# A change to a kernel

A Trainium2 kernel in raw Bass. Each change is traced through the code before it is run; then its result is given, and at the end why.

## The inputs

From the reference program:

~~~python
kernel_name = 'mk_gnn_resnorm_d1_gnn_r8_579c97'
_drawn_inputs = setup_inputs
def setup_inputs(seed: int=0):
    np.random.seed(seed)
    _w = jnp.asarray
    def _rec_inputs():
        import jax
        import jax.numpy as jnp
        _gk = jax.random.key(seed)
        x = -0.0001006 + 1 * jax.random.normal(jax.random.fold_in(_gk, 1), (6250, 96), jnp.float32)
        _s = jax.random.randint(jax.random.fold_in(_gk, 2), (50000,), 0, 6250, jnp.int32)
        _d = jax.random.randint(jax.random.fold_in(_gk, 3), (50000,), 0, 6250, jnp.int32)
        _loop = jnp.arange(6250, dtype=jnp.int32)
        src = jnp.concatenate([_s, _d, _loop])
        dst = jnp.concatenate([_d, _s, _loop])
        _o = jnp.argsort(dst, stable=True)
        src = src[_o]
        dst = dst[_o]
        return (x, src, dst)
    x, src, dst = _rec_inputs()
    def _L0_gnn_setup():
        import jax, jax.numpy as jnp
        import numpy as np
        N_NODES = 6250
        N_EDGES = 100000
        D_MODEL = 96
        HEADS = 4
        key = jax.random.key(seed)
        ks = jax.random.split(key, 6)
        scale = 1.0 / np.sqrt(D_MODEL)
        return {'embeds': jax.random.normal(ks[0], (N_NODES, D_MODEL), dtype=jnp.float32), 'qW': jax.random.normal(ks[1], (D_MODEL, D_MODEL), dtype=jnp.float32) * scale, 'kW': jax.random.normal(ks[2], (D_MODEL, D_MODEL), dtype=jnp.float32) * scale, 'vW': jax.random.normal(ks[3], (D_MODEL, D_MODEL), dtype=jnp.float32) * scale, 'rows': jax.random.randint(ks[4], (N_EDGES,), 0, N_NODES, dtype=jnp.int32), 'cols': jax.random.randint(ks[5], (N_EDGES,), 0, N_NODES, dtype=jnp.int32)}
    _L0_gnn_all = _L0_gnn_setup()
    _L0_gnn_in = {k: v for k, v in _L0_gnn_all.items() if k in ('qW', 'kW', 'vW')}
    del _L0_gnn_all
    return {'x': x, 'src': src, 'dst': dst, 'L0_gnn_qW': _L0_gnn_in['qW'], 'L0_gnn_kW': _L0_gnn_in['kW'], 'L0_gnn_vW': _L0_gnn_in['vW']}
def setup_inputs(seed=0):
    import zlib
    import numpy as np
    out = dict(_drawn_inputs(seed))
    spreads = {}
    factors = {}
    for name, (base, spread) in spreads.items():
        noise = np.random.default_rng([zlib.crc32(name.encode()), seed]).standard_normal(out[name].shape)
        drawn = base * np.exp(spread * noise) if base else spread * noise
        out[name] = jnp.asarray(drawn.astype(out[name].dtype))
    for name, factor in factors.items():
        out[name] = (out[name] * factor).astype(out[name].dtype)
    return out
~~~

## The kernel

This version passes the check below. Parts that the changes do not touch are left out, as marked.

~~~python
import concourse.bass as bass
from concourse import mybir
from contextlib import ExitStack
def gnn(nc, x, src, dst, qW, kW, vW, out):
    f32, i32, u16 = mybir.dt.float32, mybir.dt.int32, mybir.dt.uint16
    f16, bf16 = mybir.dt.float16, mybir.dt.bfloat16
    ALU = mybir.AluOpType
    ACT = mybir.ActivationFunctionType
    AX = mybir.AxisListType
    P = 128
    N, D = x.shape
    E = src.shape[0]
    HEADS = 4
    DH = D // HEADS
    NB = (N + P - 1) // P
    LASTB = N - (NB - 1) * P
    EP, EC = 125, E // 125
    assert EP * EC == E
    RW = D + HEADS
    U = 5
    R = 8
    SU = 10
    KD = 4
    L = 2
    LS = (3, 4, 4, 4, 4)
    Y = 6
    GC = [140, 110, 130, 160, 160, 150]
    G = len(GC)
    assert sum(GC) == EC and all(c % SU == 0 for c in GC)
    PAD = NB * (P - 1)
    TS, GT, left = [], [], 0
    for g, c in enumerate(GC):
        held = EP * c + left
# ... lines 34 to 39 left out
    PAIRS = -(-NB // 2)
    assert PAIRS % U == 0
    MT = 2 * PAIRS
    GT.append(MT + alone)
    XC = PAD // P + U
    GW = [t + XC for t in GT[:-1]] + GT[-1:]
    NCH = -(-max(TS) // P)
    IW = P * NCH + 1
    assert XC <= min(GT) and max(GW) <= 3 * P and NCH <= 4
    H = SU
    GK = [c // H for c in GC]
    ROUNDS = [[(k, min(k + 10, K)) for k in range(0, K, 10)] for K in GK]
    TV0 = [sum(len(r) for r in ROUNDS[:g]) for g in range(G + 1)]
    KMAX = max(GK)
    C0 = [sum(GC[:g]) for g in range(G + 1)]
    V0 = [c // SU for c in C0]
    B0 = [sum(GT[:g]) // U for g in range(G + 1)]
    T0 = [b * U for b in B0]
    NT, NBT = T0[G], B0[G]
    NG = NBT - PAIRS // U
    MB = B0[G - 1]
    CMAX, TMAX = max(GC), max(TS)
    assert TMAX + 1 <= 512 and P * TMAX < 1 << 16 and IW >= max(GW)
    PC = 7
    NPC = NB // PC
    assert NPC * PC == NB
    PLAN = []
    def gathered(n):
        if not isinstance(n, int) or n >= MB + MT // U:
            return n - PAIRS // U
        return n if n < MB else MB + (n - MB) // 2
    def last_use(k):
        if k < MB:
            return k
        return MB + 2 * (k - MB) + 1 if k < MB + PAIRS // U else k + PAIRS // U
    def plan_iters(m, count, units=()):
        units = list(units) + [()] * (count - len(units))
        PLAN.append(("iters", m, 0, units))
        return m + count
    def plan_last(m):
        looped = max(m, MB + MT // U + 1)
        PLAN.append(("iters", m, 0, [()] * (looped - m)))
        reps = max(0, NBT - L - looped) // R
        PLAN.append(("loop", looped, reps))
        PLAN.append(("iters", looped + reps * R, 0, [()] * (NBT + 2 - looped - reps * R)))
    def shares(count, parts):
        return [count * k // parts for k in range(parts + 1)]
    def plan():
        def rank(g):
            return ([f"mark{i}" for i in range(4)] + [f"tally{r}" for r in range(len(ROUNDS[g]))]
                    + ["pair0", "pair1", "pair2", "pay", "count", "base0", "base1", "bounds"]
                    + [f"sel{i}" for i in range(7)] + ["table", "tree", "own"])
# ... lines 92 to 125 left out
    kv_dram = nc.dram_tensor("kv_table", [NB * P, 2 * D], f32).ap()
    with ExitStack() as ctx:
        def sb(name, shape, dt):
            return ctx.enter_context(nc.sbuf_tensor(name, shape, dt))
        def pb(name, shape, dt):
            return ctx.enter_context(nc.psum_tensor(name, shape, dt))
        def sem(name):
            return ctx.enter_context(nc.semaphore(name))
        iota_i = sb("iota_i", [P, IW], i32)
        iota_f = sb("iota_f", [P, IW], f32)
        iota_s = sb("iota_s", [P, P, SU], f16)
        pos_h = sb("pos_h", [EP, GC[0]], f16)
        iota_u = sb("iota_u", [P, NB], u16)
        part_i = sb("part_i", [P, 1], i32)
        part_f = sb("part_f", [P, 1], f32)
        ident_f = sb("ident_f", [P, P], f32)
        iota_t = sb("iota_t", [P, P, U], bf16)
        ident_bf = sb("ident_bf", [P, P], bf16)
        tri_h = sb("tri_h", [P, P], f16)
        ones_h = sb("ones_h", [P, P], f16)
        last_p = sb("last_p", [P, 1], f32)
        weigh_h = sb("weigh_h", [P, P], f16)
        rows_f = sb("rows_f", [P, 4], f32)
        times_f = sb("times_f", [P, 4], f32)
        plus_f = sb("plus_f", [P, 4], f32)
        ident_h = sb("ident_h", [P, P], f16)
        w_all = sb("w_all", [D, 3 * D], f32)
        xlast = sb("xlast", [P, D], f32)
        qt = sb("qt", [P, NB, D], f32)
        acc = sb("acc", [P, NB, RW], f32)
        src_i = sb("src_i", [EP, EC], i32)
        dst_i = sb("dst_i", [EP, EC], i32)
        tmp_i = sb("tmp_i", [EP, CMAX], i32)
        bin_u = sb("bin_u", [EP, CMAX], u16)
        pay_a = sb("pay_a", [EP, EC], f16)
        pay_b = sb("pay_b", [EP, EC], f16)
        pos_p = sb("pos_p", [EP, EC], f16)
        pos_t = sb("pos_t", [EP, EC], f32)
        rank_u = sb("rank_u", [EP, CMAX], u16)
        same_u = sb("same_u", [EP, CMAX], u16)
        steps_m = sb("steps_m", [P, max(NB * CMAX, 2 * NPC * PC * D)], f16)
        place_m = sb("place_m", [EP, max(14 * CMAX, 6 * P * SU)], u16)
        kst_m = sb("kst_m", [EP, NB * (KMAX + 2)], f16)
        kb_m = sb("kb_m", [EP, NB * (KMAX + 2)], u16)
        cnt_f = sb("cnt_f", [EP, NB], f32)
        cnt = sb("cnt", [EP, NB], f16)
        step_i = sb("step_i", [EP, NB], i32)
        step_lo = sb("step_lo", [EP, NB], i32)
        need_i = sb("need_i", [P, NB], i32)
        need = sb("need", [P, NB], f32)
        whole_i = sb("whole_i", [P, NB], i32)
        whole = sb("whole", [P, NB], f32)
        rest_i = sb("rest_i", [P, NB], i32)
        rest = sb("rest", [P, NB], f32)
        ends = sb("ends", [P, 4, NB], f32)
# ... lines 181 to 183 left out
        extra = sb("extra", [P, 1], f32)
        coef = sb("coef", [NB, 4], f16)
        after = sb("after", [NB, IW], f16)
        wafter = sb("wafter", [NB, max(GW)], f16)
        where = sb("where", [P, NCH], f32)
        whose = sb("whose", [P, NCH], f32)
        choice = sb("choice", [P, NCH, max(GW)], f16)
        broken = sb("broken", [P, NCH, NB], f16)
        goes_on = sb("goes_on", [NB, P * NCH], f16)
        dif = sb("dif", [P, 2, P * NCH], f16)
        turned = sb("turned", [P, 2, NCH, P], f16)
        part = sb("part", [NB, 2, P], f16)
        over = sb("over", [P, 2, XC], f16)
        over_b = sb("over_b", [1, XC], f16)
        firstp = sb("firstp", [P, NB], f32)
        endp = sb("endp", [P, NB], f32)
        LW = P * SU
        lhs_m = place_m[:, 0:6 * LW].bitcast(f16)
        lhs_1 = lhs_m[:, 0:2 * LW].rearrange("p (i q c) -> p i q c", i=2, c=SU)
        lhs_a = lhs_m[:, 2 * LW:4 * LW].rearrange("p (i q c) -> p i q c", i=2, c=SU)
        lhs_b = lhs_m[:, 4 * LW:6 * LW].rearrange("p (i q c) -> p i q c", i=2, c=SU)
        theta = steps_m[0:EP, 0:2 * SU * (TMAX + 1)].rearrange("p (i c t) -> p i c t", i=2, c=SU)
        cum_a = sb("cum_a", [P, max(TMAX + 1, max(GT))], f32)
        cum_b = sb("cum_b", [P, TMAX + 1], f32)
        bits_a = sb("bits_a", [P, max(GT)], i32)
        bits_b = sb("bits_b", [P, max(GT)], i32)
        spread_f = cum_a
        flip = sb("flip", [EP, CMAX], i32)
        dst_s = sb("dst_s", [P, NG * U], i32)
        loc_s = sb("loc_s", [P, NT], bf16)
        blk_s = sb("blk_s", [1, NT], i32)
        kv = sb("kv", [P, R, U, 2 * D], f32)
        ohb = sb("ohb", [P, 4, P, U], bf16)
        onehT = sb("onehT", [P, 2, U * P], f32)
        oneh = sb("oneh", [P, 2, U, P], f32)
        T1 = TS[0] + 1
        iota_d = oneh[:, :, :, :].rearrange("p i u n -> p (i u n)").bitcast(f16)[:, 0:T1 * KD]
        iota_d = iota_d.rearrange("p (t c) -> p t c", c=KD)
        theta_d = onehT[0:EP, :, :].rearrange("p i n -> p (i n)").bitcast(f16)[:, 0:2 * T1 * KD]
        theta_d = theta_d.rearrange("p (i t c) -> p i t c", i=2, c=KD)
        prod = sb("prod", [P, 2, U * D], f32)
# ... lines 225 to 237 left out
        CH = PC * D
        stg = kv_m[:, 0:3 * 3 * CH].rearrange("p (i b d) -> p i b d", i=3, d=3 * D)
        xc = acc_m[:, 0:4 * CH].rearrange("p (i b d) -> p i b d", i=4, d=D)
        xT = [acc_m[0:D, 4 * CH + i * PC * P:4 * CH + (i + 1) * PC * P].rearrange("p (b n) -> p b n", n=P)
              for i in range(2)]
        def end_bufs(memory, first):
            return [memory[:, i * CH:(i + 1) * CH].rearrange("p (b d) -> p b d", d=D)
                    for i in range(first, first + NPC)]
        xe = end_bufs(steps_m[:, 0:2 * NPC * CH].bitcast(f32), 0)
        yout = end_bufs(kv_m, 0)
        PARTS = [(0, 1), (1, 3), (3, 5), (5, NPC)]
        HALF = 4
        ps_a = pb("ps_a", [P, 512], f32)
        ps_b = pb("ps_b", [P, 512], f32)
        ps_t = [pb(f"ps_t{i}", [P, 512], f32) for i in range(2)]
        ps_q = [pb(f"ps_q{i}", [P, 512], f32) for i in range(2)]
        ps_r = [pb(f"ps_r{i}", [P, 512], f32) for i in range(2)]
        ps_p = ps_r + ps_t
        ps_last = [ps_r[(NBT - 1) % R % 2]] + ps_q + ps_t
        s_x = [sem(f"s_x{i}") for i in range(4)]
        s_xe = [sem(f"s_xe{i}") for i in range(NPC)]
        s_two = sem("s_two")
        s_xl = sem("s_xl")
        s_w = sem("s_w")
        s_src = [sem("s_src0"), sem("s_src1")]
        s_dst = sem("s_dst")
# ... lines 264 to 285 left out
        s_lhs_a = sem("s_lhs_a")
        s_lhs = sem("s_lhs")
# ... lines 288 to 290 left out
        s_bin = sem("s_bin")
# ... lines 292 to 298 left out
        s_cum = sem("s_cum")
# ... lines 300 to 325 left out
        def wait(eng, s, v):
            if not (isinstance(v, int) and v <= 0):
                eng.wait_ge(s, v)
        def follow(eng, tiles, unit, pieces):
            for what in PLAN:
# ... lines 331 to 335 left out
                elif what[0] == "iters":
                    _, m0, g, units = what
                    for k, vs in enumerate(units):
                        late = eng is nc.tensor
                        sorts = [(g, v - late, (v - late) % 2) for v in vs if V0[g] <= v - late < V0[g + 1]]
                        tiles(m0 + k, (m0 + k) % R, sorts if unit else ())
                elif what[2]:
                    _, m0, reps = what
# ... lines 344 to 346 left out
        def sort_stretch(eng, unit, g, v0, v1):
            if not unit:
                return
            a = min(v1, v0 + 2)
            b = a + max(0, v1 - 1 - a) // 2 * 2
            for v in range(v0, a):
                unit(g, v, v % 2)
            if b > a:
                with eng.Fori(a, b - 1, 2) as i:
                    for k in range(2):
                        unit(g, i + k, (a + k) % 2)
            for v in range(b, v1):
                unit(g, v, v % 2)
        def there(n):
            return not isinstance(n, int) or 0 <= n < NBT
        def blocks_of(engine, n):
            return nc.values_load_multi_w_load_instructions(
                blk_s[0:1, bass.ds(n * U, U)], engines=[engine], min_val=0, max_val=NB - 1,
                skip_runtime_bounds_check_because="clamped when the table is made")[1]
        block = ctx.enter_context(nc.Block())
        @block.sync
        def _(sp):
            def load_x(i, to, slot_sem):
                n = PC if i < NPC - 1 else PC - 1
                sp.dma_start(to[:, 0:n, :],
                             x[i * PC * P:(i * PC + n) * P, :].rearrange("(b p) d -> p b d", p=P)).then_inc(slot_sem, 16)
            src_rows = src.rearrange("(p c) -> p c", c=EC)
            sp.dma_start(src_i[:, 0:GC[0]], src_rows[:, 0:GC[0]]).then_inc(s_src[0], 16)
            load_x(0, xc[:, 0], s_x[0])
            for i, w in enumerate((qW, kW, vW)):
                sp.dma_start(w_all[:, i * D:(i + 1) * D], w).then_inc(s_w, 16)
            load_x(1, xc[:, 1], s_x[1])
            sp.dma_start(dst_i[:, :], dst.rearrange("(p c) -> p c", c=EC)).then_inc(s_dst, 16)
            for i in (2, 3):
                load_x(i, xc[:, i], s_x[i])
            sp.wait_ge(s_xpad, 1)
            sp.dma_start(xlast[0:LASTB, :], x[(NB - 1) * P:N, :]).then_inc(s_xl, 16)
            sp.dma_start(src_i[:, GC[0]:EC], src_rows[:, GC[0]:EC]).then_inc(s_src[1], 16)
            kv_rows = kv_dram.rearrange("(i b p) d -> i p b d", p=P, b=PC)
            for i in range(NPC):
# ... lines 387 to 390 left out
                sp.dma_start(kv_rows[i], stg[:, i % 3, :, D:3 * D]).then_inc(s_kvst[i % 3], 16)
            sp.wait_ge(s_bin, V0[G])
            for i in range(NPC):
                load_x(i, xe[i], s_xe[i])
# ... lines 395 to 406 left out
        def _(pool):
# ... lines 408 to 416 left out
            def copy_q(i):
                pool.wait_ge(s_prjc, PC * (i + 1))
                nc.gpsimd.tensor_copy(qt[:, i * PC:(i + 1) * PC, :], stg[:, i % 3, :, 0:D]).then_inc(s_qi, 1)
# ... lines 420 to 426 left out
            for g in range(G):
                pool.wait_ge(s_sorted, g + 1)
                for n in range(B0[g], B0[g + 1] if g < G - 1 else NG):
# ... lines 430 to 435 left out
                    for u in range(U):
# ... lines 437 to 439 left out
                        ).then_inc(s_kv[nm], 16)
            pool.wait_ge(s_bin, V0[G])
            for i in range(NPC):
                pool.wait_ge(s_den, 1 if i == 0 else 2)
                wait(pool, s_two, i)
                y = acc[:, i * PC:(i + 1) * PC, 0:D].rearrange("p b (h d) -> p b h d", h=HEADS)
                nc.gpsimd.tensor_tensor(y, y, den[:, i * PC:(i + 1) * PC, :].unsqueeze(3)
                                        .to_broadcast([P, PC, HEADS, DH]), ALU.mult).then_inc(s_div, 1)
        @block.tensor
        def _(pe):
            def transpose_x(i):
                pe.wait_ge(s_x[i % 4], 16 * (i // 4 + 1))
                if i == 0:
                    pe.wait_ge(s_const, 1)
                if i == NPC - 1:
                    pe.wait_ge(s_xl, 16)
                for h, (a, b) in enumerate(((0, 4), (4, PC))):
                    wait(pe, s_xtc, 2 * i + h - 1)
                    for j in range(a, b):
                        xb = xlast[:, :] if i * PC + j == NB - 1 else xc[:, i % 4, j, :]
                        last = nc.tensor.transpose(ps_q[h][0:D, (j - a) * P:(j - a + 1) * P], xb, ident_f[:, :])
                    last.then_inc(s_xt, 1)
            def project(i):
                for j in range(PC):
                    b = i * PC + j
                    if j == 0 or j == 4:
                        pe.wait_ge(s_xtc, 2 * i + 1 + (j == 4))
                    if j == 0 and i == 0:
                        pe.wait_ge(s_w, 48)
                    wait(pe, s_prjc, b - 3)
                    nc.tensor.matmul(ps_p[b % 4][:, 0:3 * D], xT[i % 2][:, j, :], w_all[:, :],
                                     start=True, stop=True).then_inc(s_prj, 1)
            def tally(g, r):
                C, K = GC[g], GK[g]
# ... lines 474 to 476 left out
                if r == 0:
                    pe.wait_ge(s_mark, g + 1)
                    wait(pe, s_sorted, g)
                if r >= 2:
                    pe.wait_ge(s_tev, TV0[g] + r - 1)
                for j in range(H):
                    last = nc.tensor.matmul(ps[0:EP, 0:NB * (b - a)], ident_h[0:EP, 0:EP],
                                            marks[:, :, j * K + a:j * K + b], start=j == 0, stop=j == H - 1)
                last.then_inc(s_tally, 1)
            def count(g):
                pe.wait_ge(s_cnt, g + 1)
                nc.tensor.matmul(ps_a[:, 0:NB], tri_h[0:EP, :], cnt[:, :], start=True, stop=True)
                nc.tensor.matmul(ps_a[:, 64:64 + NB], ones_h[0:EP, :], cnt[:, :],
                                 start=True, stop=True).then_inc(s_pre, 1)
            def table(g):
                w = GW[g] if g < G - 1 else alone
                pe.wait_ge(s_after, g + 1)
                nc.tensor.matmul(ps_a[:, 0:w], weigh_h[0:NB, :], wafter[:, 0:w], start=True, stop=g == 0)
                if g:
                    nc.tensor.matmul(ps_a[:, 0:XC], ones_h[0:1, :], over_b[0:1, :], start=False, stop=True)
                for k in range(NCH):
                    for i in range(2):
                        last = nc.tensor.matmul(ps_a[:, 480 + 2 * k:482 + 2 * k], after[:, k * P + i:(k + 1) * P + i],
                                                coef[:, 2 * i:2 * i + 2], start=i == 0, stop=i == 1)
                last.then_inc(s_tab, 1)
            def turn(g):
                if g:
                    pe.wait_ge(s_choose, g + 1)
                    pe.wait_ge(s_part, g)
                for i, ps in enumerate((ps_a, ps_b)):
                    pe.wait_ge(s_dif, 2 * g + i + 1)
                    for k in range(NCH):
                        to = ps[:, k * P:(k + 1) * P]
                        last = nc.tensor.matmul(to, dif[:, i, k * P:(k + 1) * P], ident_h[:, :],
                                                start=True, stop=g == 0)
                        if g:
                            last = nc.tensor.matmul(to, goes_on[:, k * P:(k + 1) * P], part[:, i, :],
                                                    start=False, stop=True)
                    last.then_inc(s_turn, 1)
            def pick(g):
                w, parts = GW[g], [(k, min(P, TS[g] - k * P)) for k in range(-(-TS[g] // P))]
                pe.wait_ge(s_choose, g + 1)
                for i, ps in enumerate((ps_a, ps_b)):
                    pe.wait_ge(s_turned, 2 * g + i + 1)
                    for k, n in parts:
                        last = nc.tensor.matmul(ps[:, 0:w], turned[0:n, i, k, :], choice[0:n, k, 0:w],
                                                start=k == 0, stop=g == 0 and k == len(parts) - 1)
                    if g:
                        at = 0 if g < G - 1 else MT
                        last = nc.tensor.matmul(ps[:, at:at + XC], ident_h[:, :], over[:, i, :], start=False, stop=True)
                    if g < G - 1:
                        for k, n in parts:
                            last = nc.tensor.matmul(ps[0:NB, 3 * P:4 * P], broken[0:n, k, :], turned[0:n, i, k, :],
                                                    start=k == 0, stop=k == len(parts) - 1)
                    last.then_inc(s_pick, 1)
            def unit(g, v, vm):
                w = TS[g] + 1
                first = isinstance(v, int) and v == V0[g]
                last = isinstance(v, int) and v == V0[g + 1] - 1
                if first:
                    pe.wait_ge(s_blk, g + 1)
                pe.wait_ge(s_theta, v + 1)
                for ps, lhs, s_made in ((ps_a, lhs_a, s_lhs_a), (ps_b, lhs_b, s_lhs)):
                    pe.wait_ge(s_made, v + 1)
                    for j in range(SU):
                        steps = theta_d[:, vm, :, j] if g == 0 and j < KD else theta[:, vm, j, 0:w]
                        mm = nc.tensor.matmul(ps[:, 0:w], lhs[:, vm, :, j], steps,
                                              start=first and j == 0, stop=last and j == SU - 1)
                    if last and ps is ps_a:
                        mm.then_inc(s_half, 1)
                mm.then_inc(s_bin, 1)
            def tiles(m, mm, sorts):
                n, nm = m + 1, (mm + 1) % R
                if there(n):
                    blks = blocks_of(mybir.EngineType.PE, n)
                    if isinstance(n, int) and n == 0:
                        pe.wait_ge(s_qi, NPC)
                    pe.wait_ge(s_oneT, n + 1)
                    wait(pe, s_prod, n - 1)
                    for u in range(U):
                        last = nc.tensor.matmul(ps_q[nm % 2][:, u * D:(u + 1) * D],
                                                onehT[:, nm % 2, u * P:(u + 1) * P],
                                                qt[:, bass.ds(blks[u], 1), :].rearrange("p a d -> p (a d)"),
                                                start=True, stop=True)
                    last.then_inc(s_q, 1)
                n, nm = m - 1, (mm - 1) % R
                if there(n):
                    pe.wait_ge(s_wv, n + 1)
                    pe.wait_ge(s_onf, n + 1)
                    wait(pe, s_acc, U * (n - 1))
                    for u in range(U):
                        final = isinstance(n, int) and n == NBT - 1
                        to = ps_last[u][:, 0:RW] if final else ps_r[nm % 2][:, u * RW:(u + 1) * RW]
                        last = nc.tensor.matmul(to, oneh[:, nm % 2, u, :], wv[:, nm % 2, u, :],
                                                start=True, stop=True)
                        if final:
                            last.then_inc(s_last, 1)
                    if not final:
                        last.then_inc(s_res, 1)
                n, nm = m + 2, (mm + 2) % R
                if there(n):
                    pe.wait_ge(s_one, n + 1)
                    wait(pe, s_oneT, n - 1)
                    for u in range(U):
                        last = nc.tensor.transpose(ps_t[nm % 2][:, u * P // 2:(u + 1) * P // 2].bitcast(bf16),
                                                   ohb[:, nm % 4, :, u], ident_bf[:, :])
                    last.then_inc(s_ot, 1)
                for sort in sorts:
                    unit(*sort)
# ... lines 586 to 588 left out
        def _(act):
            act.wait_ge(s_ramp, 1)
            nc.scalar.activation(iota_s[:, :, :], iota_f[:, 0:P].unsqueeze(2).to_broadcast([P, P, SU]), ACT.Copy)
            nc.scalar.activation(iota_d, iota_f[:, 0:T1].unsqueeze(2).to_broadcast([P, T1, KD]), ACT.Copy)
            nc.scalar.activation(iota_t[:, :, :], iota_f[:, 1:P + 1].unsqueeze(2).to_broadcast([P, P, U]),
                                 ACT.Copy).then_inc(s_wide, 1)
            def copy_xt(i):
                for h, (a, b) in enumerate(((0, 4), (4, PC))):
                    act.wait_ge(s_xt, 2 * i + h + 1)
                    wait(act, s_prj, (i - 2) * PC + b)
                    nc.scalar.activation(xT[i % 2][:, a:b, :].rearrange("p b n -> p (b n)"),
                                         ps_q[h][0:D, 0:(b - a) * P], ACT.Copy).then_inc(s_xtc, 1)
            def project(i):
                if i >= 3:
                    act.wait_ge(s_qi, i - 2)
                    act.wait_ge(s_kvst[i % 3], 16 * (i // 3))
                for j in range(PC):
                    b = i * PC + j
                    act.wait_ge(s_prj, b + 1)
                    nc.scalar.activation(stg[:, i % 3, j, :], ps_p[b % 4][:, 0:3 * D],
                                         ACT.Copy).then_inc(s_prjc, 1)
            def unit(g, v, vm, halves=(0, 1)):
                if isinstance(v, int) and v == V0[g]:
                    act.wait_ge(s_pos, g + 1)
                if 0 in halves:
                    wait(act, s_bin, v - 1)
                    act.sem_inc(s_past, 1)
                w = TS[g] + 1
                for j in range(KD if g == 0 else 0, SU):
                    if j * 2 // SU in halves:
                        last = nc.scalar.activation(theta[:, vm, j, 0:w], iota_f[0:EP, 0:w], ACT.Sign, scale=-1.0,
                                                    bias=pos_t[:, bass.ds(v * SU + j, 1)])
                if 1 in halves:
                    last.then_inc(s_theta, 1)
            def tally(g, r):
                K = GK[g]
                a, b = ROUNDS[g][r]
                if r == 0:
                    wait(act, s_pos, g)
                act.wait_ge(s_tally, TV0[g] + r + 1)
                kst = kst_m[:, 0:NB * (K + 2)].rearrange("p (b k) -> p b k", b=NB)
                nc.scalar.activation(kst[:, :, 2 + a:2 + b],
                                     (ps_a, ps_b)[r % 2][0:EP, 0:NB * (b - a)].rearrange("p (b k) -> p b k", b=NB),
                                     ACT.Copy).then_inc(s_tev, 1)
            def lower(g):
                w = TS[g] + 1
                act.wait_ge(s_half, g + 1)
                wait(act, s_sorted, g)
                nc.scalar.activation(cum_a[:, 0:w], ps_a[:, 0:w], ACT.Copy).then_inc(s_cum, 1)
                act.wait_ge(s_bin, V0[g + 1])
                nc.scalar.activation(cum_b[:, 0:w], ps_b[:, 0:w], ACT.Copy).then_inc(s_cum, 1)
            def turn(g):
                wait(act, s_pick, 2 * g)
                for i, ps in enumerate((ps_a, ps_b)):
                    act.wait_ge(s_turn, 2 * g + i + 1)
                    nc.scalar.activation(turned[:, i, :, :], ps[:, 0:P * NCH].rearrange("p (k n) -> p k n", n=P),
                                         ACT.Copy).then_inc(s_turned, 1)
            def tiles(m, mm, sorts):
                if sorts:
                    unit(*sorts[0], halves=(0,))
                n, nm = m, mm
                if there(n):
                    act.wait_ge(s_clip, n + 1)
                    nc.scalar.activation(wv[:, nm % 2, :, D:RW],
                                         clipped[:, nm % 2, :].rearrange("p (u h) -> p u h", h=HEADS),
                                         ACT.Exp).then_inc(s_exp, 1)
                n, nm = m + 2, (mm + 2) % R
                if there(n):
                    wait(act, s_q, n - 1)
                    act.wait_ge(s_ot, n + 1)
                    nc.scalar.activation(onehT[:, nm % 2, :], ps_t[nm % 2][:, 0:U * P // 2].bitcast(bf16),
                                         ACT.Copy).then_inc(s_oneT, 1)
                n, nm = m + 1, (mm + 1) % R
                if there(n):
                    wait(act, s_res, n - 1)
                    act.wait_ge(s_one, n + 1)
                    nc.scalar.activation(oneh[:, nm % 2, :, :], ohb[:, nm % 4, :, :].rearrange("p n u -> p u n"),
                                         ACT.Copy).then_inc(s_onf, 1)
                if sorts:
                    unit(*sorts[0], halves=(1,))
                for sort in sorts[1:]:
                    unit(*sort)
            follow(act, tiles, unit, {"lift": copy_xt, "project": project, "lower": lower, "turn": turn,
                                      **{f"tally{r}": lambda g, r=r: tally(g, r) for r in range(max(len(r) for r in ROUNDS))}})
            act.wait_ge(s_wv, NBT)
            def root(j):
                a, b = PARTS[j][0] * PC, PARTS[j][1] * PC
                act.wait_ge(s_var, j + 1)
                nc.scalar.activation(std[:, a:b], var[:, a:b], ACT.Sqrt).then_inc(s_std, 1)
            root(0)
            for j, (a, b) in enumerate(PARTS):
                act.wait_ge(s_inv, j + 1)
                for i in range(a, min(b, NPC - 1)):
                    for k in range(PC if i < NPC - 2 else HALF):
# ... lines 683 to 689 left out
        def _(dve):
            own = [0]
            def link(ins):
                own[0] += 1
                ins.then_inc(s_own, 1)
                dve.wait_ge(s_own, own[0])
# ... lines 696 to 710 left out
            def group_views(g):
                C, K = GC[g], GK[g]
                return (C, steps_m[0:EP, 0:NB * C].rearrange("p (b c) -> p b c", b=NB),
                        place_m[:, 0:14 * C].rearrange("p (b c) -> p b c", c=C),
                        kst_m[:, 0:NB * (K + 2)].rearrange("p (b k) -> p b k", b=NB),
                        kb_m[:, 0:NB * (K + 2)].rearrange("p (b k) -> p b k", b=NB))
            def mark(g, i):
                C, c0, c1 = GC[g], C0[g], C0[g + 1]
                s, t = src_i[:, c0:c1], tmp_i[:, 0:C]
                steps = group_views(g)[1]
                if i == 0:
                    if g < 2:
                        dve.wait_ge(s_src[g], 16)
                    link(nc.vector.tensor_scalar(t, s, 7, None, ALU.logical_shift_right))
                    link(nc.vector.tensor_copy(bin_u[:, 0:C], t))
                    link(nc.vector.tensor_scalar(flip[:, 0:C], s, 7, 1, ALU.logical_shift_right, ALU.bitwise_and))
                    link(nc.vector.tensor_scalar(flip[:, 0:C], flip[:, 0:C], float(P - 1), None, ALU.mult))
                for b in range(NB * i // 4, NB * (i + 1) // 4):
                    last = nc.vector.tensor_scalar(steps[:, b, :], bin_u[:, 0:C], float(b), None, ALU.is_equal)
                if i == 3:
                    last.then_inc(s_mark, 1)
            def pay(g):
                C, c0, c1 = GC[g], C0[g], C0[g + 1]
                s, d, t = src_i[:, c0:c1], dst_i[:, c0:c1], tmp_i[:, 0:C]
                if g == 0:
                    dve.wait_ge(s_dst, 16)
                link(nc.vector.tensor_scalar(s, s, P - 1, 3, ALU.bitwise_and, ALU.logical_shift_left))
                link(nc.vector.tensor_scalar(t, d, 10, None, ALU.logical_shift_right))
                link(nc.vector.scalar_tensor_tensor(pay_a[:, c0:c1], s, 8.0, t, ALU.add, ALU.add))
                link(nc.vector.tensor_scalar(t, d, 1023, None, ALU.bitwise_and))
                link(nc.vector.tensor_copy(pay_b[:, c0:c1], t))
                if g == 0:
                    for held in (pay_a, pay_b):
                        twice = held[:, c0:c1].rearrange("p (v c) -> p v c", c=SU)[:, :, 0:KD]
                        link(nc.vector.tensor_scalar(twice, twice, 2.0, None, ALU.mult))
            def pair(g, i):
                C, K = GC[g], GK[g]
                if i == 0:
                    link(nc.vector.tensor_scalar(rank_u[:, 0:K], bin_u[:, 0:K], 0.0, None, ALU.mult))
                for d in range(1 + 3 * i, 4 + 3 * i):
                    to = rank_u if d == 1 else same_u
                    link(nc.vector.tensor_tensor(to[:, d * K:C], bin_u[:, d * K:C], bin_u[:, 0:C - d * K],
                                                 ALU.is_equal))
                    if d > 1:
                        link(nc.vector.tensor_tensor(rank_u[:, d * K:C], rank_u[:, d * K:C], same_u[:, d * K:C],
                                                     ALU.add))
            def count(g):
                K = GK[g]
# ... lines 759 to 814 left out
            def table(g):
# ... lines 816 to 833 left out
                elif g < G - 1:
                    nc.vector.scalar_tensor_tensor(extra[:, :], wlast, float(-GT[g]), extra[:, :], ALU.add, ALU.add)
                nc.vector.tensor_scalar(whose[:, :], to[:, :, 1], float(-P * 8), None, ALU.add).then_inc(s_blk, 1)
                dve.wait_ge(s_blk, g + 1)
            def in_turns(a):
                return a.rearrange("p (q h r) -> p q h r", h=2, r=U)
            def by_half(a):
                return a.rearrange("p (q r h) -> p q h r", h=2, r=U)
# ... lines 842 to 855 left out
            def base(g, i):
                K = GK[g]
                n = 4 if K > 20 else 2
                for q in range(n * i // 2, n * (i + 1) // 2):
                    b0, b1 = NB * q // n, NB * (q + 1) // n
                    a, b = b0 * (K + 2), b1 * (K + 2)
                    link(nc.vector.tensor_tensor_scan(kb_m[:, a:b], kst_m[:, a:b], kst_m[:, a:b],
                                                      0.0 if b0 == 0 else endp[0:EP, b0 - 1:b0], ALU.add, ALU.max))
            def select(g, i):
                C, steps, pl, _, kb = group_views(g)
                K, n = GK[g], NB // 7
                bs = slice(n * i, n * (i + 1))
                to = pl[:, 0:n, :] if i == 0 else pl[:, n:2 * n, :]
                link(nc.vector.tensor_tensor(to.rearrange("p b (j k) -> p b j k", k=K),
                                             steps[:, bs, :].rearrange("p b (j k) -> p b j k", k=K),
                                             kb[:, bs, 1:K + 1].unsqueeze(2).to_broadcast([EP, n, H, K]), ALU.mult))
                if i:
                    link(nc.vector.tensor_tensor(pl[:, 0:n, :], pl[:, 0:n, :], pl[:, n:2 * n, :], ALU.add))
            def tree(g):
                C, _, pl, _, _ = group_views(g)
                for n, h in ((7, 3), (4, 2), (2, 1)):
                    link(nc.vector.tensor_tensor(pl[:, 0:h, :], pl[:, 0:h, :], pl[:, n - h:n, :], ALU.add))
            def own_position(g):
                C, _, pl, _, _ = group_views(g)
                c0, c1 = C0[g], C0[g + 1]
                t, s = tmp_i[:, 0:C], src_i[:, c0:c1]
                link(nc.vector.tensor_tensor(t, pl[:, 0, :], rank_u[:, 0:C], ALU.add))
                link(nc.vector.scalar_tensor_tensor(s, t, P - 1, flip[:, 0:C], ALU.bitwise_and, ALU.bitwise_xor))
                link(nc.vector.tensor_copy(pos_p[:, c0:c1], s))
                link(nc.vector.tensor_scalar(t, t, 7, None, ALU.logical_shift_right))
                if g == 0:
                    link(nc.vector.tensor_scalar(pos_h[:, :], t, 0.5, None, ALU.add))
                nc.vector.tensor_scalar(pos_t[:, c0:c1], t, 0.5, None, ALU.add).then_inc(s_pos, 1)
                dve.wait_ge(s_pos, g + 1)
            def unit(g, v, vm, between=lambda i: None):
                if isinstance(v, int) and v == 0:
                    dve.wait_ge(s_wide, 1)
                wait(dve, s_bin, v - 1)
                cols = bass.ds(v * SU, SU)
                def spread(a):
                    return a[:, cols].unsqueeze(1).to_broadcast([EP, P, SU])
                if g == 0:
                    nc.vector.tensor_tensor(theta_d[:, vm, :, :], iota_d[0:EP, :, :],
                                            pos_h[:, cols].unsqueeze(1).to_broadcast([EP, T1, SU])[:, :, 0:KD],
                                            ALU.is_le)
                wait(dve, s_lhs, v - 1)
                nc.vector.tensor_tensor(lhs_1[:, vm, :, :], iota_s[0:EP, :, :], spread(pos_p),
                                        ALU.is_equal).then_inc(s_one_lhs, 1)
                between(0)
                dve.wait_ge(s_one_lhs, v + 1)
                nc.vector.tensor_tensor(lhs_a[:, vm, :, :], lhs_1[:, vm, :, :], spread(pay_a),
                                        ALU.mult).then_inc(s_lhs_a, 1)
                between(1)
                nc.vector.tensor_tensor(lhs_b[:, vm, :, :], lhs_1[:, vm, :, :], spread(pay_b),
                                        ALU.mult).then_inc(s_lhs, 1)
            def differ(g):
                T = TS[g]
                if g == 0:
                    dve.wait_ge(s_zero, 1)
                for i, cum in enumerate((cum_a, cum_b)):
                    dve.wait_ge(s_cum, 2 * g + i + 1)
                    nc.vector.tensor_tensor(dif[:, i, 0:T], cum[:, 0:T], cum[:, 1:T + 1],
                                            ALU.subtract).then_inc(s_dif, 1)
            def pick(g):
                T, t0 = GT[g], T0[g]
                to = loc_s[:, t0:t0 + T]
                a, b, pad = bits_a[:, 0:T], bits_b[:, 0:T], spread_f[:, 0:T]
                dve.wait_ge(s_pick, 2 * g + 1)
                link(nc.vector.tensor_copy(a, ps_a[:, 0:T]))
                at = iota_i[:, 0:T]
                link(nc.vector.tensor_scalar(at, a, 4, None, ALU.logical_shift_right))
                nc.vector.tensor_scalar(pad, at, 0.0, part_f[:, 0:1], ALU.is_equal, ALU.mult)
                nc.vector.tensor_copy(to, at)
                nc.vector.tensor_scalar(a, a, 14, 9, ALU.bitwise_and, ALU.logical_shift_left)
                dve.wait_ge(s_pick, 2 * g + 2)
# ... lines 931 to 949 left out
            coming = {}
            def tiles(m, mm, sorts):
                def add_up(u):
                    n, nm = m - 2, (mm - 2) % R
                    if there(n):
                        wait(dve, s_acc, n * U + u)
                        from_ps = ps_r[nm % 2][:, u * RW:(u + 1) * RW]
                        if isinstance(n, int) and n == NBT - 1:
                            dve.wait_ge(s_last, u + 1)
                            from_ps = ps_last[u][:, 0:RW]
                        at = acc[:, bass.ds(blks[u], 1), :].rearrange("p a d -> p (a d)")
                        nc.vector.tensor_tensor(at, at, from_ps, ALU.add).then_inc(s_acc, 1)
                def build():
                    n, nm = m + 2, (mm + 2) % R
                    if there(n):
                        wait(dve, s_ot, n - 3)
                        wait(dve, s_onf, n - 3)
                        nc.vector.tensor_tensor(ohb[:, nm % 4, :, :], iota_t[:, :, :],
                                                loc_s[:, bass.ds(n * U, U)].unsqueeze(1).to_broadcast([P, P, U]),
                                                ALU.is_equal).then_inc(s_one, 1)
                def multiply():
                    n, nm = m, mm
                    if there(n):
                        k, km = gathered(n), (gathered(n) if isinstance(n, int) else nm - PAIRS // U) % R
                        dve.wait_ge(s_kv[km], (k - km) * (16 * U // R) + 16 * U)
                        dve.wait_ge(s_q, n + 1)
                        nc.vector.tensor_tensor(prod[:, nm % 2, :].rearrange("p (u d) -> p u d", u=U),
                                                ps_q[nm % 2][:, 0:U * D].rearrange("p (u d) -> p u d", u=U),
                                                kv[:, km, :, 0:D], ALU.mult).then_inc(s_prod, 1)
                def weigh():
                    n, nm = m - 1, (mm - 1) % R
                    if there(n):
                        km = (gathered(n) if isinstance(n, int) else nm - PAIRS // U) % R
                        dve.wait_ge(s_exp, n + 1)
                        nc.vector.tensor_tensor(
                            wv[:, nm % 2, :, 0:D].rearrange("p u (h d) -> p u h d", h=HEADS),
                            kv[:, km, :, D:2 * D].rearrange("p u (h d) -> p u h d", h=HEADS),
                            wv[:, nm % 2, :, D:RW].unsqueeze(3).to_broadcast([P, U, HEADS, DH]),
                            ALU.mult).then_inc(s_wv, 1)
                def reduce():
                    n, nm = m, mm
                    if there(n):
                        dve.wait_ge(s_prod, n + 1)
                        nc.vector.tensor_reduce(score[:, nm % 2, :],
                                                prod[:, nm % 2, :].rearrange("p (h d) -> p h d", d=DH),
                                                axis=AX.X, op=ALU.add).then_inc(s_score, 1)
                def clip():
                    n, nm = m, mm
                    if there(n):
                        dve.wait_ge(s_score, n + 1)
                        nc.vector.tensor_scalar(clipped[:, nm % 2, :], score[:, nm % 2, :], -10.0, 10.0,
                                                ALU.max, ALU.min).then_inc(s_clip, 1)
# ... lines 1002 to 1061 left out
            def spread_of(j):
                a, b = PARTS[j][0] * PC, PARTS[j][1] * PC
                dve.wait_ge(s_bn, PARTS[j][1])
                nc.vector.tensor_tensor(var[:, a:b], stats[:, a:b, 2], stats[:, a:b, 5], ALU.add)
                nc.vector.tensor_tensor(both[:, a:b], stats[:, a:b, 1], stats[:, a:b, 4], ALU.add)
                link(nc.vector.tensor_tensor(apart[:, a:b], stats[:, a:b, 1], stats[:, a:b, 4], ALU.subtract))
                nc.vector.tensor_scalar(var[:, a:b], var[:, a:b], 1.0 / D, 1e-5, ALU.mult, ALU.add)
                link(nc.vector.scalar_tensor_tensor(apart[:, a:b], apart[:, a:b], 0.25, apart[:, a:b],
                                                    ALU.mult, ALU.mult))
                nc.vector.tensor_tensor(var[:, a:b], var[:, a:b], apart[:, a:b], ALU.add).then_inc(s_var, 1)
            def scale_of(j):
                a, b = PARTS[j][0] * PC, PARTS[j][1] * PC
                dve.wait_ge(s_std, j + 1)
                link(nc.vector.reciprocal(inv[:, a:b], std[:, a:b]))
                nc.vector.scalar_tensor_tensor(shift[:, a:b], both[:, a:b], -0.5, inv[:, a:b],
                                               ALU.mult, ALU.mult).then_inc(s_inv, 1)
# ... lines 1078 to 1096 left out
_INS = ['x', 'src', 'dst', 'L0_gnn_qW', 'L0_gnn_kW', 'L0_gnn_vW']
_OUTS = [((6250, 96), 'float32')]
def kernel(**inputs):
# ... lines 1100 to 1105 left out
    for name in _INS:
        a = _np.ascontiguousarray(inputs[name])
        arrays[f"in_{name}_dram"] = a
        args.append(nc.dram_tensor(f"in_{name}_dram", a.shape, _mybir.dt.from_np(a.dtype), kind="ExternalInput").ap())
    for i, (shape, dtype) in enumerate(_OUTS):
        dt = _mybir.dt.from_np(_np.dtype(dtype))
        args.append(nc.dram_tensor(f"out_{i}_dram", shape, dt, kind="ExternalOutput").ap())
# ... lines 1113 to 1117 left out
~~~

## The check

Each version is built for the chip and then run in the instruction-level simulator with its race detector on. The run must end, and the outputs must be finite and agree with the reference within bounds. A version can fail by a data race, a semaphore race, a deadlock, NaN or inf, wrong values, a read of memory that it has not written, or a refusal by the build. The simulator fills memory that was never written with NaN and refuses most reads of bytes that still belong to an earlier tile.

## Change 1, to the kernel above

~~~diff
--- before.py
+++ after.py
@@ -157,9 +157,7 @@
         dst_i = sb("dst_i", [EP, EC], i32)
         tmp_i = sb("tmp_i", [EP, CMAX], i32)
         bin_u = sb("bin_u", [EP, CMAX], u16)
-        pay_a = sb("pay_a", [EP, EC], f16)
-        pay_b = sb("pay_b", [EP, EC], f16)
-        pos_p = sb("pos_p", [EP, EC], f16)
+        held = sb("held", [EP, 3, CMAX], f16)
         pos_t = sb("pos_t", [EP, EC], f32)
         rank_u = sb("rank_u", [EP, CMAX], u16)
         same_u = sb("same_u", [EP, CMAX], u16)
@@ -197,7 +195,11 @@
         over_b = sb("over_b", [1, XC], f16)
         firstp = sb("firstp", [P, NB], f32)
         endp = sb("endp", [P, NB], f32)
+        ps_b_m = pb("ps_b", [P, 512], f32)
         LW = P * SU
+        held_b = ps_b_m[0:EP, :].bitcast(f16)[:, 0:3 * CMAX].rearrange("p (i c) -> p i c", i=3)
+        def payload(g):
+            return [(held_b if g else held)[:, i, 0:GC[g]] for i in range(3)]
         lhs_m = place_m[:, 0:6 * LW].bitcast(f16)
         lhs_1 = lhs_m[:, 0:2 * LW].rearrange("p (i q c) -> p i q c", i=2, c=SU)
         lhs_a = lhs_m[:, 2 * LW:4 * LW].rearrange("p (i q c) -> p i q c", i=2, c=SU)
@@ -248,7 +250,7 @@
         PARTS = [(0, 1), (1, 3), (3, 5), (5, NPC)]
         HALF = 4
         ps_a = pb("ps_a", [P, 512], f32)
-        ps_b = pb("ps_b", [P, 512], f32)
+        ps_b = ps_b_m
         ps_t = [pb(f"ps_t{i}", [P, 512], f32) for i in range(2)]
         ps_q = [pb(f"ps_q{i}", [P, 512], f32) for i in range(2)]
         ps_r = [pb(f"ps_r{i}", [P, 512], f32) for i in range(2)]
@@ -357,6 +359,8 @@
                         unit(g, i + k, (a + k) % 2)
             for v in range(b, v1):
                 unit(g, v, v % 2)
+        def sums_of(g):
+            return (ps_a, ps_b) if g == 0 else (ps_a[:, 0:256], ps_a[:, 256:512])
         def there(n):
             return not isinstance(n, int) or 0 <= n < NBT
         def blocks_of(engine, n):
@@ -536,13 +540,13 @@
                 if first:
                     pe.wait_ge(s_blk, g + 1)
                 pe.wait_ge(s_theta, v + 1)
-                for ps, lhs, s_made in ((ps_a, lhs_a, s_lhs_a), (ps_b, lhs_b, s_lhs)):
+                for to, lhs, s_made in zip(sums_of(g), (lhs_a, lhs_b), (s_lhs_a, s_lhs)):
                     pe.wait_ge(s_made, v + 1)
                     for j in range(SU):
                         steps = theta_d[:, vm, :, j] if g == 0 and j < KD else theta[:, vm, j, 0:w]
-                        mm = nc.tensor.matmul(ps[:, 0:w], lhs[:, vm, :, j], steps,
+                        mm = nc.tensor.matmul(to[:, 0:w], lhs[:, vm, :, j], steps,
                                               start=first and j == 0, stop=last and j == SU - 1)
-                    if last and ps is ps_a:
+                    if last and lhs is lhs_a:
                         mm.then_inc(s_half, 1)
                 mm.then_inc(s_bin, 1)
             def tiles(m, mm, sorts):
@@ -632,11 +636,14 @@
                                      ACT.Copy).then_inc(s_tev, 1)
             def lower(g):
                 w = TS[g] + 1
+                sums = sums_of(g)
                 act.wait_ge(s_half, g + 1)
                 wait(act, s_sorted, g)
-                nc.scalar.activation(cum_a[:, 0:w], ps_a[:, 0:w], ACT.Copy).then_inc(s_cum, 1)
+                if g:
+                    act.wait_ge(s_bin, V0[g + 1])
+                nc.scalar.activation(cum_a[:, 0:w], sums[0][:, 0:w], ACT.Copy).then_inc(s_cum, 1)
                 act.wait_ge(s_bin, V0[g + 1])
-                nc.scalar.activation(cum_b[:, 0:w], ps_b[:, 0:w], ACT.Copy).then_inc(s_cum, 1)
+                nc.scalar.activation(cum_b[:, 0:w], sums[1][:, 0:w], ACT.Copy).then_inc(s_cum, 1)
             def turn(g):
                 wait(act, s_pick, 2 * g)
                 for i, ps in enumerate((ps_a, ps_b)):
@@ -732,16 +739,17 @@
             def pay(g):
                 C, c0, c1 = GC[g], C0[g], C0[g + 1]
                 s, d, t = src_i[:, c0:c1], dst_i[:, c0:c1], tmp_i[:, 0:C]
+                upper, lower = held[:, 0, 0:C], held[:, 1, 0:C]
                 if g == 0:
                     dve.wait_ge(s_dst, 16)
                 link(nc.vector.tensor_scalar(s, s, P - 1, 3, ALU.bitwise_and, ALU.logical_shift_left))
                 link(nc.vector.tensor_scalar(t, d, 10, None, ALU.logical_shift_right))
-                link(nc.vector.scalar_tensor_tensor(pay_a[:, c0:c1], s, 8.0, t, ALU.add, ALU.add))
+                link(nc.vector.scalar_tensor_tensor(upper, s, 8.0, t, ALU.add, ALU.add))
                 link(nc.vector.tensor_scalar(t, d, 1023, None, ALU.bitwise_and))
-                link(nc.vector.tensor_copy(pay_b[:, c0:c1], t))
+                link(nc.vector.tensor_copy(lower, t))
                 if g == 0:
-                    for held in (pay_a, pay_b):
-                        twice = held[:, c0:c1].rearrange("p (v c) -> p v c", c=SU)[:, :, 0:KD]
+                    for part_of in (upper, lower):
+                        twice = part_of.rearrange("p (v c) -> p v c", c=SU)[:, :, 0:KD]
                         link(nc.vector.tensor_scalar(twice, twice, 2.0, None, ALU.mult))
             def pair(g, i):
                 C, K = GC[g], GK[g]
@@ -881,7 +889,11 @@
                 t, s = tmp_i[:, 0:C], src_i[:, c0:c1]
                 link(nc.vector.tensor_tensor(t, pl[:, 0, :], rank_u[:, 0:C], ALU.add))
                 link(nc.vector.scalar_tensor_tensor(s, t, P - 1, flip[:, 0:C], ALU.bitwise_and, ALU.bitwise_xor))
-                link(nc.vector.tensor_copy(pos_p[:, c0:c1], s))
+                link(nc.vector.tensor_copy(held[:, 2, 0:C], s))
+                if g:
+                    nc.vector.tensor_scalar(ps_b_m[0:EP, 0:3 * CMAX // 2].bitcast(i32),
+                                            held[:, :, :].rearrange("p i c -> p (i c)").bitcast(i32),
+                                            0, None, ALU.bitwise_or)
                 link(nc.vector.tensor_scalar(t, t, 7, None, ALU.logical_shift_right))
                 if g == 0:
                     link(nc.vector.tensor_scalar(pos_h[:, :], t, 0.5, None, ALU.add))
@@ -892,21 +904,23 @@
                     dve.wait_ge(s_wide, 1)
                 wait(dve, s_bin, v - 1)
                 cols = bass.ds(v * SU, SU)
+                here = cols if g == 0 else slice(v * SU - C0[g], v * SU - C0[g] + SU)
+                upper, lower, place = payload(g)
                 def spread(a):
-                    return a[:, cols].unsqueeze(1).to_broadcast([EP, P, SU])
+                    return a[:, here].unsqueeze(1).to_broadcast([EP, P, SU])
                 if g == 0:
                     nc.vector.tensor_tensor(theta_d[:, vm, :, :], iota_d[0:EP, :, :],
                                             pos_h[:, cols].unsqueeze(1).to_broadcast([EP, T1, SU])[:, :, 0:KD],
                                             ALU.is_le)
                 wait(dve, s_lhs, v - 1)
-                nc.vector.tensor_tensor(lhs_1[:, vm, :, :], iota_s[0:EP, :, :], spread(pos_p),
+                nc.vector.tensor_tensor(lhs_1[:, vm, :, :], iota_s[0:EP, :, :], spread(place),
                                         ALU.is_equal).then_inc(s_one_lhs, 1)
                 between(0)
                 dve.wait_ge(s_one_lhs, v + 1)
-                nc.vector.tensor_tensor(lhs_a[:, vm, :, :], lhs_1[:, vm, :, :], spread(pay_a),
+                nc.vector.tensor_tensor(lhs_a[:, vm, :, :], lhs_1[:, vm, :, :], spread(upper),
                                         ALU.mult).then_inc(s_lhs_a, 1)
                 between(1)
-                nc.vector.tensor_tensor(lhs_b[:, vm, :, :], lhs_1[:, vm, :, :], spread(pay_b),
+                nc.vector.tensor_tensor(lhs_b[:, vm, :, :], lhs_1[:, vm, :, :], spread(lower),
                                         ALU.mult).then_inc(s_lhs, 1)
             def differ(g):
                 T = TS[g]
~~~

### Trace

1. The diff, in order.
- `pay_a`, `pay_b`, `pos_p` ([125, 850] f16 each) become one `held` [125, 3, CMAX], with CMAX = 160.
- `ps_b` is allocated earlier as `ps_b_m`. `held_b` is an f16 view of its first 480 elements. `payload(g)` picks `held` for g = 0 and `held_b` otherwise.
- `sums_of(g)`: banks `ps_a` and `ps_b` for g = 0, and the two 256-column halves of `ps_a` for g >= 1.
- PE `unit` writes those destinations. `s_half` now follows `lhs is lhs_a`.
- ACT `lower` reads those halves, with an extra wait on `s_bin` for g >= 1.
- `pay` writes `held[:, 0]` and `held[:, 1]`.
- `own_position` writes `held[:, 2]`, and for g >= 1 copies all of `held` to PSUM as int32.
- DVE `unit` reads the payload with a group-relative slice.

2. Space and allocation. SBUF falls from 3 * 850 * 2 = 5100 bytes to 960 bytes per partition. PSUM still has ps_a, ps_b and three pairs, which is 8 banks. `pb` is defined before its new use. No space problem.

3. Does the view fit? `ps_b_m[0:EP, :]` gives 1024 f16 elements, and 3 * 160 = 480 are used, in one bank. The copy writes 240 int32 words, and `held` is 480 f16 = 240 words. VectorE may write PSUM in 4-byte dtypes only, as the Trainium skill's PSUM page says, and this write is 4-byte. Reads may be f16 at element alignment. In each `unit` product only `spread(...)` is in PSUM; the other tensor input is in SBUF, so the limit of one PSUM tensor input holds. Bitwise operations pass raw bits.

4. Group-relative indices. C0 = 0, 140, 250, 380, 540, 700 and V0 = 0, 14, 25, 38, 54, 70, with V0[6] = 85. For g = 1, v = 14 gives columns 0:10, and v = 24 gives 100:110, inside GC[1] = 110. For g = 5, v = 84 gives 140:150. The slices are in bounds. A slice with loop expressions is a documented form of indexing.

5. Is the copied source fully written? For g = 0, `pay` and `own_position` write columns 0:140 of each third. For g = 1 they write 0:110. The copy for g = 1 reads `held[:, :, :]`, columns 0:160. No printed line writes 140:160 before g = 3 (C = 160). So groups 1 and 2 copy 20 unwritten columns per third. Units of g = 1 and 2 read only 0:110 and 0:130, so these bytes never reach a sum. The read is an integer one; whether the check objects to unwritten bytes taken as int32 is not settled by the printed code. A memset of `held` could only be in omitted lines. This stays a possible G.

6. Is the copy ordered before the unit reads it? The copy carries no increment, but the next `link(...)` increments `s_own` and waits, and `s_pos` is waited later. The vector queue is strict FIFO, and the in-order successor's completion is awaited before the first `unit`. The producer of `held[:, 2]` is linked directly. Closed by those waits.

7. Does PE touch bank `ps_b` while DVE reads or writes payload? `tally(g)` begins after `wait(pe, s_sorted, g)`, so after the previous group's sort. Its odd rounds use `ps_b`, and `kst` is filled from them before base, select and own in the rank order. The consumer's wait on `s_tev` is in omitted lines. Later, PE `turn(g)` writes `ps_b` only after `s_dif` reaches 2g + 2. That needs both `s_cum` increments, which need `s_bin >= V0[g + 1]`, and the last unit's `s_bin` needs its `s_lhs`, the last payload read. Between these points PE `unit` for g >= 1 avoids `ps_b`. This path closes.

8. Does ACT read `ps_a` while PE still writes its other half? `s_half` comes after the last lhs_a product, with ten lhs_b products still to write the same bank. The new `if g: act.wait_ge(s_bin, V0[g + 1])` closes the bank collision. For g = 0 the sums are in different banks, so the old order holds.

9. Do the halves have room? The exact TS formula is left out. A bound from `held = EP * c + left`, with at most 49 * 127 = 6223 of `left` counted and `PAD` = 6223 added, is 32446 / 128, about 253 for c = 160. So w is about 254, below 256. The halves are disjoint if the omitted rounding adds little.

10. Are the accumulation flags right for two groups in one bank? Take g = 1. At v = 14, `first` is true. For lhs_a, j = 0 has start=True on `ps_a[:, 0:w]`, and j = 1..9 accumulate. Then lhs_b, j = 0, also has `start=first and j == 0`, True, on `ps_a[:, 256:256 + w]`. By the Trainium skill's PSUM page, a `first_mm` matmul clears the written bits of the whole 2 KiB bank over the quadrants it writes. Both outputs cover all 128 partitions, so the bits of columns 0:w go clear. The data stays.

11. Follow it to v = 15. The lhs_a matmul j = 0 has start=False and finds clear bits on columns 0:w, so it overwrites and sets them. The ten contributions of v = 14 to the upper payload vanish. j = 1..9 and v = 16..24 accumulate normally. The lower half at 256 has no later start, so it keeps all 11 units. The middle trip v = 19 has no start and both halves add. At the last trip v = 24 `stop` is true, and it does not restore anything.

12. Does any line restore the first half? `lower` copies `sums[0][:, 0:w]` straight into `cum_a`, and `differ` subtracts adjacent columns. For the 125 * 10 = 1250 edges of the first unit, the upper payload (src row in block, +1 marker, dst high bits) is absent, while `cum_b` has their low bits. DVE `pick` does `logical_shift_right` by 4 on `a` and treats `is_equal` 0 as padding, so those edges turn into padding positions with finite values. The same loss occurs at v = 25, 38, 54 and 70. Roughly 6250 of 106250 edges lose their row, without any NaN. Deterministic, and no race.

13. Could this hang? Every changed increment keeps its count: `s_half` once per group, `s_bin` once per unit, `s_cum` twice per group. ACT's added wait is on PE units that depend on ACT's `theta`. The same wait already stood before the second copy, so nothing new is required of the plan beyond `lower` coming after the last unit. No deadlock appears.

14. Weighing. The certain fault on every schedule is the second start in the shared `ps_a` bank, which by the PSUM page discards the first unit's upper sums for g = 1..5; dropped edges would change softmax sums and outputs far past a rounding bound. The copy of never-written columns 140:160 comes earlier, but is integer, unused, and only possibly objected to. The forecast is finite wrong values, with an unwritten read as the second candidate.

Verdict before the run: it gives wrong values (chance of passing: 4 in 100).

### Result

The version read memory that it had not written, or went out of bounds.

~~~text
RuntimeError: Attempt to read data for sbuf tensor held (id: 32) accessed memory that's partially uninitialized
~~~

## Trying a fix

Step 5 found this: tensor `held` in the message is the source of the int32 copy, partially uninitialized in columns 140:160. The copy must stop at `C` in each third. Steps 10 to 12 name a second fault, the lower half's start, mended too.

~~~diff
--- before.py
+++ after.py
@@ -546,5 +546,6 @@
                         steps = theta_d[:, vm, :, j] if g == 0 and j < KD else theta[:, vm, j, 0:w]
                         mm = nc.tensor.matmul(to[:, 0:w], lhs[:, vm, :, j], steps,
-                                              start=first and j == 0, stop=last and j == SU - 1)
+                                              start=first and j == 0 and (g == 0 or lhs is lhs_a),
+                                              stop=last and j == SU - 1 and (g == 0 or lhs is lhs_b))
                     if last and lhs is lhs_a:
                         mm.then_inc(s_half, 1)
@@ -892,6 +893,7 @@
                 link(nc.vector.tensor_copy(held[:, 2, 0:C], s))
                 if g:
-                    nc.vector.tensor_scalar(ps_b_m[0:EP, 0:3 * CMAX // 2].bitcast(i32),
-                                            held[:, :, :].rearrange("p i c -> p (i c)").bitcast(i32),
+                    to_w = ps_b_m[0:EP, 0:3 * CMAX // 2].bitcast(i32).rearrange("p (i c) -> p i c", i=3)
+                    from_w = held[:, :, :].rearrange("p i c -> p (i c)").bitcast(i32).rearrange("p (i c) -> p i c", i=3)
+                    nc.vector.tensor_scalar(to_w[:, :, 0:C // 2], from_w[:, :, 0:C // 2],
                                             0, None, ALU.bitwise_or)
                 link(nc.vector.tensor_scalar(t, t, 7, None, ALU.logical_shift_right))
~~~

Every `C` is even, so `C // 2` words cover exactly the written columns, at the offsets `held_b` reads. The single start clears the bank's bits; the lower half's first product then overwrites and the upper sums survive. One stop ends both halves, after which `lower` reads. No count changes. The remaining risks are the width of `TS`, which likely fits 256 columns, and omitted users of `ps_b` between copy and units. Chance of passing: 83 in 100.

The patched version failed with a data race.

~~~text
PsumBankConflict: PSUM bank conflict (core 0): PE WRITE(ps_a) and the earlier Activation READ(ps_a) both use PSUM bank 1, partitions 0-31, and nothing orders them: the earlier instruction is Activation instruction #309 and engine PE is only synchronized with Activation instructions through #308. Two engines may not access one 2048-byte PSUM bank within the same 32-partition quadrant at the same time, reads included and whether or not their bytes overlap (here partitions 0-127 on Activation and 0-127 on PE): the bank is one single-ported RAM per partition and the hardware does not arbitrate. On trn2 the NEFF runs to completion and NRT reports TRAINIUM_NC_ERROR_TYPE_PSUM_COLLISION (NRT_EXEC_COMPLETED_WITH_ERR, code 1004), a colliding read can return corrupted data and a colliding Activation or DVE write is mostly dropped; measured for every pairing of a PE write, an Activation read or write and a DVE read or write in one block, clean across quadrants and across banks. Order the two with a semaphore wait, or put them on different banks. (neuron-cc's scheduler fences such pairs, in a pas
~~~

### A second try, on top of the first

The first try's faults no longer show; another that they hid does. The message, cut at its end, names a PE write and the earlier Activation read #309 in `ps_a`, with PE synchronized only through #308. For g >= 1 both copies in `lower` read `ps_a`: likely #308 fills `cum_a` and #309 `cum_b`. `turn(g)` writes `ps_a` after `s_dif` reaches 2g + 1, which needs only the first `s_cum` increment; the second copy may still be reading columns 256:256 + w. `sums_of` set this off, since the second copy formerly read `ps_b`. PE must see both copies done before its first write. `s_dif` at 2g + 2 proves that, and `turn` waits for it anyway before `ps_b`, so the wait moves ahead for g >= 1.

~~~diff
--- before.py
+++ after.py
@@ -509,5 +509,5 @@
                     pe.wait_ge(s_part, g)
                 for i, ps in enumerate((ps_a, ps_b)):
-                    pe.wait_ge(s_dif, 2 * g + i + 1)
+                    pe.wait_ge(s_dif, 2 * g + (2 if g else i + 1))
                     for k in range(NCH):
                         to = ps[:, k * P:(k + 1) * P]
~~~

The second `s_dif` increment follows DVE's wait for the second `s_cum`, hence both Activation reads, so the bank is free when `turn` writes it. `differ` needs nothing from `turn`, so the earlier wait closes no cycle. Group 0 keeps its separate banks and its old counts. What remains is any collision on `ps_b` in omitted lines, now that DVE holds payload there, and the width of `TS`; both seem unlikely to fail. Chance of passing: 85 in 100.

The patched version passed the check.

The run confirms the three hunks together, in the simulator and not on a chip; no run tested the start and stop hunk alone. The last wait cures the race but adds more order than needed: before its first write `turn` now also awaits the second subtraction in `differ`. With the old `s_dif` waits kept, a PE wait for `s_cum` at 2g + 2 before that write would suffice. Before the second try the first writes of `turn(g)` waited for `s_dif` only at 2g + 1, which is why the first `s_cum` increment was enough. "The first try's faults no longer show" overstates: only the unwritten read had shown.

## Why change 1 failed

The check decides: every byte that a VectorE copy like this one reads must have been written, whatever its dtype or use. Separate per-group columns protected this before. For this fault only the checker objects, since `unit` reads inside `0:GC[g]`.

The second run's message gives the rule: two engines must be ordered per bank and quadrant, even on disjoint columns. Separate banks protected `lower`. On a chip that race can corrupt the read, and the second start would lose the first unit's upper sums.

The trace in hindsight. Step 5 found the exact read and the exact columns, then called the objection "not settled" because the copy is an integer one. Step 14 ranked it second although it "comes earlier". The stated check makes no exception for integers or unused results, so the unwritten read fails on every schedule, before any output is compared.

Steps 10 to 12 hold by the PSUM page's zero region; that fault was never run alone, and the patched version lacks it.

Step 8 closed the collision inside `lower` but missed the next PE writer, `turn` with i = 0. Besides `s_dif`, it waits for `s_choose` and `s_part`, whose increments are in omitted lines; the second run's message, with the pass once only the `s_dif` wait had moved, shows that these waits did not order it after the second copy either.

To carry over. When per-group data moves into one reused buffer sized to the largest group, compare the width of each whole-buffer copy with what earlier and current groups have written. Under this check an unwritten tail fails even when its bits are never used. When a read moves to another PSUM bank, recheck the waits between that read and every access to the bank by another engine, reads included.
